# A change to a kernel

A Trainium2 kernel in raw Bass. Each change is traced through the code before it is run; then its result is given, and at the end why.

## The inputs

From the reference program:

~~~python
kernel_name = 'mk_conv_attn_hybrid_d2_conv_nchw512_r4_a742fb'
~~~

The reference program's inputs, by name, type and shape:

~~~text
x: float32 [4, 128, 16, 16]
L0_conv_gn_g: float32 [128]
L0_conv_gn_b: float32 [128]
L0_conv_pin_w: float32 [128, 128]
L0_conv_pin_b: float32 [128]
L0_conv_ln1_g: float32 [128]
L0_conv_ln1_b: float32 [128]
L0_conv_vproj_w: float32 [128, 128]
L0_conv_vproj_b: float32 [128]
L0_conv_mvp_w: float32 [128, 128]
L0_conv_mvp_b: float32 [128]
L0_conv_soff_w: float32 [128, 128]
L0_conv_soff_b: float32 [128]
L0_conv_attw_w: float32 [128, 64]
L0_conv_attw_b: float32 [64]
L0_conv_mop_w: float32 [128, 128]
L0_conv_mop_b: float32 [128]
L0_conv_dout_w: float32 [128, 128]
L0_conv_dout_b: float32 [128]
L0_conv_ln3_g: float32 [128]
L0_conv_ln3_b: float32 [128]
L0_conv_geglu_w: float32 [128, 1024]
L0_conv_geglu_b: float32 [1024]
L0_conv_dense_w: float32 [512, 128]
L0_conv_dense_b: float32 [128]
L0_conv_pout_w: float32 [128, 128]
L0_conv_pout_b: float32 [128]
L1_attn_wq: float32 [128, 128]
L1_attn_wk: float32 [128, 128]
L1_attn_wv: float32 [128, 128]
L1_attn_wproj: float32 [128, 128]
L1_ffn_gate_weight: float32 [16, 128]
L1_ffn_w1: float32 [16, 512, 128]
L1_ffn_w2: float32 [16, 128, 512]
~~~

## The kernel

This version passes the check below. Parts that the changes do not touch are left out, as marked.

~~~python
from contextlib import ExitStack
import concourse.bass as bass
from concourse import mybir
ALU = mybir.AluOpType
ACT = mybir.ActivationFunctionType
AX_X = mybir.AxisListType.X
F32 = mybir.dt.float32
BF16 = mybir.dt.bfloat16
F32R = mybir.dt.float32r
U32 = mybir.dt.uint32
I32 = mybir.dt.int32
P = 128
B, C, HW = 4, 128, 256
T = B * HW
TILES = T // P
HALF = T // 2
NH, DH, NP = 8, 16, 8
HP = NH * NP
GROUPS = 8
NK = 3
# ... lines 21 to 25 left out
E, TOPK, F = 16, 2, 512
FT = F // P
GE = 4
EPS = 1e-5
ROUND = 1.5 * 2 ** 23
def columns(**widths):
    at, where = 0, {}
    for name, n in widths.items():
# ... lines 34 to 40 stand in the diff
RAT, RTOTAL = columns(mvp_b=C, soff_b=2 * HP, attw_b=HP, pin_b=C, dout_b=C, pout_b=C)
def build(nc, x, weights, vectors, rows, w1_t, w2_t, out):
    with ExitStack() as ctx:
        def sb(name, shape, dt=F32):
            return ctx.enter_context(nc.sbuf_tensor(name, shape, dt))
        def sem(name):
            return ctx.enter_context(nc.semaphore(name))
        ps = ctx.enter_context(nc.psum_tensor("ps", [P, 8, 512], F32))
# ... lines 49 to 54 stand in the diff
        one_less_sq = sb("one_less_sq", [P, 1])
        expert_i = sb("expert_i", [P, E], I32)
# ... lines 57 to 60 left out
        one_c = sb("one_c", [P, 1])
        zero_c = sb("zero_c", [P, E])
        shift_c = sb("shift_c", [P, NK])
# ... lines 64 to 69 left out
        w_sb = sb("w_sb", [P, WTOTAL])
        v_sb = sb("v_sb", [P, VTOTAL])
        r_sb = sb("r_sb", [P, RTOTAL])
# ... lines 73 to 77 left out
        def W(name):
            a, b = WAT[name]
            return w_sb[:, a:b]
        def V(name, j=0):
            a, _ = VAT[name]
            return v_sb[:, a + j:a + j + 1]
        def R(name):
            a, b = RAT[name]
            return r_sb[:, a:b]
# ... lines 87 to 89 left out
        xn = sb("xn", [P, T])
        t0_k = tok("t0_k")
        nrm = tok("nrm")
        q_c = sb("q_c", [P, T])
        msda_c = xn
# ... lines 95 to 109 left out
        gn_g = sb("gn_g", [P, B, 2])
# ... lines 111 to 113 left out
        gn_shift = sb("gn_shift", [P, B])
        ln_st = sb("ln_st", [P, TILES, 6])
# ... lines 116 to 127 stand in the diff
        lmax = sb("lmax", [P, TILES * NH])
        lsum = sb("lsum", [P, TILES * NH])
        aw = sb("aw", [P, TILES * NH, NP])
        y_pos = sb("y_pos", [P, TILES, HP])
        y_half = sb("y_half", [P, TILES, HP])
        pair = sb("pair", [P, TILES, HP])
        pair_sq = sb("pair_sq", [P, TILES, HP])
        terms = sb("terms", [P, TILES, NH, 4, NP], BF16)
        y_rest = sb("y_rest", [P, TILES, HP])
# ... lines 137 to 143 stand in the diff
        val_p = [arena[:, hot_words + i * n_val // 2:hot_words + (i + 1) * n_val // 2].bitcast(BF16).rearrange(
            "r (b h k d) -> r b h k d", b=B, h=NH, k=NK) for i in range(PARTS)]
        at_r = hot_words + PARTS * n_val // 2
        val_r = arena[:, at_r:at_r + n_val].rearrange("r (b h k d) -> r b h k d", b=B, h=NH, k=NK)
# ... lines 148 to 172 left out
        chosen_t = pair[:, :, :].rearrange("e a b -> e (a b)").bitcast(BF16)
        gap = sb("gap", [P, TILES])
        e2 = sb("e2", [P, TILES])
        e2p = sb("e2p", [P, TILES])
# ... lines 177 to 183 stand in the diff
        z2_l = t0_k[:, :, :].rearrange("c t k -> c (t k)")
        silu_junk = y_half[:, :, :].bitcast(BF16).rearrange("f a b -> f (a b)")
        h_sum = sb("h_sum", [P, E, FT])
        h_mean = sb("h_mean", [P, 2, FT])
        h_col = sb("h_col", [P, 2, FT, E])
        y_mean = sb("y_mean", [E, P])
# ... lines 190 to 199 stand in the diff
        lns = {n: {k: sem(f"{n}_{k}") for k in ("var", "std", "rstd", "norm", "turned", "out")}
# ... lines 201 to 208 stand in the diff
            "msda_mm msda_c_ready out_mm t1_ready t1_mm t1_c_ready")
        gate_mm, lin_mm, gelu_ready, ff_ready, x1_mm, x1_ready = sems(
            "gate_mm lin_mm gelu_ready ff_ready x1_mm x1_ready")
        qk_mm, high_ready, qk_ready, v_mm, v_ready, v_zeroed, v_placed = sems(
            "qk_mm high_ready qk_ready v_mm v_ready v_zeroed v_placed")
        sc_mm, nmax_ready, nt_mm, nmax_t_ready, st_mm, prob_ready, pv_mm = sems(
# ... lines 215 to 220 left out
        z2_parted, w1h_ready, w1_parted, mb_mm, xm_ready, h_mm, h_used = sems(
            "z2_parted w1h_ready w1_parted mb_mm xm_ready h_mm h_used")
        hmean_ready, hcol_ready, y_mm, y_ready, moe_mm, y_out_ready = sems(
# ... lines 224 to 226 left out
        def four(t, h):
# ... lines 228 to 246 stand in the diff
            sp.dma_start(w2_sb, w2_t).then_inc(ld_w2, 16)
            with sp.Fori(0, E // 2 - 1) as i:
                for n in range(2):
                    sp.wait_ge(w1_parted, 2 * i + n + 1)
                    sp.dma_start(w1_sb[:, n, :], w1_t[bass.ds(2 * i + 2 + n, 1)].rearrange("e d f -> (e d) f")).then_inc(
# ... lines 252 to 258 left out
        def _(pool):
# ... lines 260 to 265 left out
            nc.gpsimd.affine_select(out=gm, in_=gm, compare_op=ALU.is_ge, fill=0.0, base=0,
                                    pattern=[[-per, GROUPS], [0, per]], channel_multiplier=1).then_inc(pool_step, 1)
            pool.wait_ge(pool_step, 3)
            nc.gpsimd.affine_select(out=gm, in_=gm, compare_op=ALU.is_ge, fill=0.0, base=per - 1,
                                    pattern=[[per, GROUPS], [0, per]], channel_multiplier=-1).then_inc(consts, 1)
            nc.gpsimd.affine_select(out=ident[:, :], in_=ident[:, :], compare_op=ALU.not_equal, fill=1.0,
                                    base=0, pattern=[[-1, P]], channel_multiplier=1).then_inc(consts, 1)
            nc.gpsimd.iota(row_i[:, :], pattern=[[0, 1]], base=0, channel_multiplier=1).then_inc(consts, 1)
# ... lines 274 to 280 stand in the diff
            for k, (op, fill) in enumerate([(ALU.is_equal, 0.0), (ALU.not_equal, 1.0), (ALU.not_equal, 1.0)]):
# ... lines 282 to 287 stand in the diff
                pool.wait_ge(v_zeroed, slot + 1)
                for i in range(4):
                    nc.gpsimd.memset(v_wide[:, slot, :, i::4, 32 * i + AD:32 * i + AD + 1], 1.0)
            def place_values(b, slot):
                for i in range(4):
                    ins = nc.gpsimd.tensor_tensor(
# ... lines 294 to 311 left out
            with pool.Fori(0, E // 2) as i:
                for n in range(2):
                    pool.wait_ge(ld_w1[n], 16 * i + 16)
                    pool.wait_ge(h_mm, 2 * FT * i + FT * n + FT)
                    nc.gpsimd.tensor_tensor(w1_h[:, n, :], w1_sb[:, n, :],
                                            one_c[:, 0:1].to_broadcast([P, F]), ALU.mult).then_inc(w1h_ready, 1)
                    pool.wait_ge(w1h_ready, 2 * i + n + 1)
# ... lines 319 to 324 stand in the diff
                for h in range(2):
                    act.wait_ge(s["var"], h + 1)
                    nc.scalar.activation(ln_std[:, 4 * h:4 * h + 4], ln_mv[:, 4 * h:4 * h + 4, 1], ACT.Sqrt,
                                         bias=eps_c[:, 0:1]).then_inc(s["std"], 1)
            def ln_out(s, bank, dst, gain=1.0, bias=0.0):
                for h in range(2):
                    act.wait_ge(s["turned"], 4 * (h + 1))
                    nc.scalar.activation(half(dst, h), ps[:, bank + h, :], ACT.Identity,
                                         scale=gain, bias=bias).then_inc(s["out"], 1)
# ... lines 334 to 373 stand in the diff
            ln_std_of(lns["ln3"])
            ln_out(lns["ln3"], 4, hn, V("ln3_g"), V("ln3_b"))
# ... lines 376 to 395 left out
            def exp_scores(b, h):
                act.wait_ge(st_mm, AH * b + h + 1)
                act.wait_ge(pv_mm, AH * b + h + 1)
                nc.scalar.activation(prob_t[:, h % 2, :], ps[:, 2 + h % 2, :], ACT.Exp).then_inc(prob_ready, 1)
            def attend(b, slot, last):
                for h in range(AH):
                    exp_scores(b, h)
                    if h in (0, 1) and not last:
                        for n in (2 * h, 2 * h + 1):
# ... lines 405 to 411 stand in the diff
                act.wait_ge(v_mm, 4 * (h + 1))
                nc.scalar.activation(v_k[:, 4 * h:4 * h + 4, :].rearrange("k t c -> k (t c)"), ps[:, 2 + h, :], ACT.Copy).then_inc(v_ready, 1)
            with act.Fori(0, B // 2 - 1) as i:
# ... lines 415 to 438 left out
        def _(dve):
            count = [0]
            def link(ins):
                count[0] += 1
                ins.then_inc(dve_step, 1)
                dve.wait_ge(dve_step, count[0])
            def ln_stats(s, src, h):
                for t in range(4 * h, 4 * h + 4):
                    ins = nc.vector.bn_stats(ln_st[:, t, :], src[:, t, :])
                link(ins)
                for t in range(4 * h, 4 * h + 4):
                    ins = nc.vector.bn_aggr(ln_mv[:, t, :], ln_st[:, t, :])
                ins.then_inc(s["var"], 1)
            def ln_apply(s, src):
                for h in range(2):
                    dve.wait_ge(s["std"], h + 1)
                    nc.vector.reciprocal(ln_rstd[:, 4 * h:4 * h + 4], ln_std[:, 4 * h:4 * h + 4]).then_inc(s["rstd"], 1)
                    dve.wait_ge(s["rstd"], h + 1)
                    dve.wait_ge(s["var"], h + 1)
                    for t in range(4 * h, 4 * h + 4):
                        nc.vector.tensor_scalar(nrm[:, t, :], src[:, t, :], ln_mv[:, t, 0:1], ln_rstd[:, t:t + 1],
                                                ALU.subtract, ALU.mult).then_inc(s["norm"], 1)
# ... lines 461 to 468 left out
            link(ins)
            for b in range(B):
                ins = nc.vector.bn_aggr(gn_mv[:, b, :], gn_st[:, b, :])
            link(ins)
# ... lines 473 to 484 stand in the diff
            for b in range(B):
# ... lines 486 to 508 stand in the diff
            for n, scale in enumerate((AD ** -0.5, 1.0)):
                low = row_group[:, n + 1:n + 2]
# ... lines 511 to 552 stand in the diff
            link(nc.vector.tensor_reduce(l3, logits, AX_X, ALU.max))
            nc.vector.tensor_tensor(a4, logits, l3.unsqueeze(3).to_broadcast([P, TILES, NH, NP]),
# ... lines 555 to 564 stand in the diff
            link(nc.vector.tensor_tensor(aw[:, :, :], aw[:, :, :],
# ... lines 566 to 575 stand in the diff
                    for c in range(2):
                        dve.wait_ge(g_ready, 4 * i + 2 * u + c + 1 + G_CREDIT)
                        dve.wait_ge(prod_free, 4 * i + 2 * u + c + 1)
                        g = ps[:, 4 + 2 * c:6 + 2 * c, 0:NP * NK * DH].rearrange("q b (n d) -> q b n d", d=DH)
                        w = wk3[:, 4 * c + u:4 * c + u + 3:2, bass.ds(i * NP, NP), :].rearrange("q b p k -> q b (p k)")
                        nc.vector.tensor_tensor(prod[:, c, :, :, :], g,
                                                w.unsqueeze(3).to_broadcast([P, 2, NP * NK, DH]),
                                                ALU.mult).then_inc(g_free, 1)
                    for c in range(2):
                        dve.wait_ge(g_free, 4 * i + 2 * u + c + 1 + FREE_CREDIT)
                        nc.vector.tensor_reduce(msda[:, 4 * c + u:4 * c + u + 3:2, bass.ds(i, 1), :].rearrange(
                                                    "q b h d -> q b (h d)"),
# ... lines 588 to 594 stand in the diff
                dve.wait_ge(t0_ready, 3 + h)
                nc.vector.tensor_tensor(t1_k[:, 4 * h:4 * h + 4, :], psum4(2 + h), t0_k[:, 4 * h:4 * h + 4, :],
                                        ALU.add).then_inc(t1_ready, 1)
# ... lines 598 to 633 left out
            def attend(b, slot, last):
# ... lines 635 to 643 left out
                dve.wait_ge(inv_ready, b + 1)
# ... lines 645 to 651 stand in the diff
                row_max(0, h)
            max_rows(0, 0)
            with dve.Fori(0, B // 2 - 1) as i:
# ... lines 655 to 670 left out
            nc.vector.tensor_tensor(gap[:, :], top[:, :, 1], top[:, :, 0], ALU.subtract).then_inc(gap_ready, 1)
            for t in range(TILES):
                ins = nc.vector.max_index(top_i[:, t, :], top[:, t, :], lg[:, t, :])
            link(ins)
            link(nc.vector.tensor_copy(top_f[:, :, :], top_i[:, :, 0:TOPK]))
            ex = expert_f[:, :].unsqueeze(1).to_broadcast([P, TILES, E])
# ... lines 677 to 683 stand in the diff
            nc.vector.memset(lmax[:, 0:1], 0.0).then_inc(h_mm, H_CREDIT)
            nc.vector.memset(lmax[:, 1:2], 0.0).then_inc(h_used, FREE_CREDIT)
# ... lines 686 to 736 left out
        def _(pe):
            def turn(s, bank):
                for t in range(TILES):
                    pe.wait_ge(s["norm"], t + 1)
                    nc.tensor.transpose(ps[:, bank + t // 4, P * (t % 4):P * (t % 4) + P], nrm[:, t, :],
                                        ident[:, :]).then_inc(s["turned"], 1)
            def tile_of(bank, t):
                return ps[:, bank + t // 4, P * (t % 4):P * (t % 4) + P]
# ... lines 745 to 789 stand in the diff
                for p in (2 * c, 2 * c + 1):
                    ins = nc.tensor.matmul(ps[:, 2 * (c % 2) + p % 2, :],
                                           sel[:, bass.ds(i % 4, 1), p, :].rearrange("k h j -> k (h j)"),
                                           terms_t[:, bass.ds(i // 4, 1), u * HALF:(u + 1) * HALF].rearrange(
                                               "k g q -> k (g q)"))
                ins.then_inc(dist_mm, 1)
            def gather(i, u, b):
# ... lines 797 to 800 left out
                for p in range(NP):
                    for s in range(PARTS):
                        rhs = val_p[s][:, b, bass.ds(i, 1), :, :].rearrange("r h k d -> r (h k d)")
                        ins = nc.tensor.matmul(ps[:, 4 + b, p * NK * DH:(p + 1) * NK * DH], hot[:, u, p, b, :], rhs,
                                               start=(s == 0), stop=(s == PARTS - 1))
                if b % 2:
                    ins.then_inc(g_ready, 1)
# ... lines 808 to 823 stand in the diff
            for t in range(TILES):
                nc.tensor.matmul(tile_of(2, t), q_c[:, t * P:(t + 1) * P], W("dout"), start=(t % 4 == 0), stop=False,
                                 skip_group_check=True)
            for t in range(TILES):
                if t == 0:
                    pe.wait_ge(prod_free, 4 * NH + FREE_CREDIT)
                nc.tensor.transpose(tile_of(0, t), msda[:, t, :, :].rearrange("q h d -> q (h d)"),
# ... lines 831 to 837 stand in the diff
                nc.tensor.transpose(tile_of(6, t), t1_k[:, t, :], ident[:, :]).then_inc(t1_mm, 1)
            turn(lns["ln3"], 4)
# ... lines 840 to 855 left out
                nc.tensor.matmul(tile_of(4, t), t1_c[:, cols], W("pout"), start=False, stop=False)
# ... lines 857 to 934 left out
            pe.wait_ge(lns["lna"]["out"], 2)
            for n in range(4):
# ... lines 937 to 943 stand in the diff
            pe.wait_ge(v_ready, 2)
# ... lines 945 to 959 left out
            for t in range(TILES):
                pe.wait_ge(x2_ready, t // 4 + 1)
                nc.tensor.transpose(tile_of(6, t), x2_k[:, t, :], ident[:, :]).then_inc(x2_mm, 1)
            for t in range(TILES):
                pe.wait_ge(lns["lnf"]["out"], t // 4 + 1)
# ... lines 965 to 971 stand in the diff
            pe.wait_ge(x2_c_ready, 2)
            for t in range(TILES):
                ins = nc.tensor.matmul(ps[:, 7, 0:E], ones_mean[:, :], chosen[:, t, :], start=(t == 0), stop=(t == TILES - 1))
# ... lines 975 to 1042 left out
    soff_b = L("soff_b").reshape(HP, 2).transpose(1, 0).reshape(2 * HP)
# ... lines 1044 to 1052 left out
        weights=np.concatenate([parts[n] for n in WAT], axis=1),
# ... lines 1054 to 1068 left out
~~~

## The check

Each version is built for the chip and then run in the instruction-level simulator with its race detector on. The run must end, and the outputs must be finite and agree with the reference within bounds. A version can fail by a data race, a semaphore race, a deadlock, NaN or inf, wrong values, a read of memory that it has not written, or a refusal by the build. The simulator fills memory that was never written with NaN and refuses most reads of bytes that still belong to an earlier tile.

## Change 1, to the kernel above

~~~diff
--- before.py
+++ after.py
@@ -34,7 +34,7 @@
         where[name] = (at, at + n)
         at += n
     return where, at
-WAT, WTOTAL = columns(pin=C, vprojT=C, mvp=C, soff=2 * HP, attw=HP, mopT=C, dout=C,
+WAT, WTOTAL = columns(pin=C, vprojT=C, mvp=C, mopT=C, dout=C, soff=2 * HP, attw=HP,
                       geglu=2 * GE * P, denseT=GE * P, pout=C, wq=AH * HROWS, wk=AH * HROWS, wv=C, wproj=C, gate=E)
 VAT, VTOTAL = columns(gn_g=1, gn_b=1, ln1_g=1, ln1_b=1, vproj_b=1, mop_b=1,
                       ln3_g=1, ln3_b=1, geglu_b=2 * GE, dense_b=1)
@@ -49,6 +49,7 @@
         ones_mean = sb("ones_mean", [P, P])
         ident = sb("ident", [P, P])
         ident_b = sb("ident_b", [P, P], BF16)
+        ident_less = sb("ident_less", [P, P])
         group_mean = sb("group_mean", [P, P])
         row_i = sb("row_i", [P, 1], I32)
         row_f = sb("row_f", [P, 1])
@@ -116,12 +117,13 @@
         ln_mv = sb("ln_mv", [P, TILES, 2])
         ln_std = sb("ln_std", [P, TILES])
         ln_rstd = sb("ln_rstd", [P, TILES])
-        w_val = sb("w_val", [P, P])
-        w_out = sb("w_out", [P, P])
+        fused = sb("fused", [P, 4, P])
+        w_val = fused[:, 0, :]
+        w_out = fused[:, 1, :]
         w_dp = sb("w_dp", [P, GE, P])
         bias_c = sb("bias_c", [P, 3, P])
-        b_val = sb("b_val", [P, P])
-        b_out = sb("b_out", [P, P])
+        b_val = fused[:, 2, :]
+        b_out = fused[:, 3, :]
         b_dp = sb("b_dp", [P, P])
         proj = sb("proj", [P, TILES, 3 * HP])
         hat_x = sb("hat_x", [P, TILES, HP])
@@ -137,7 +139,6 @@
         hat_y = sb("hat_y", [P, NK, TILES, HP])
         wk3 = sb("wk3", [P, TILES, HP, NK])
         terms_t = sb("terms_t", [P, 2, T], BF16)
-        val = sb("val", [P, B, NH, NK, DH])
         n_val = B * NH * NK * DH
         hot_words = 2 * NP * HALF // 2
         hot = arena[:, 0:hot_words].bitcast(BF16).rearrange("r (u p b q) -> r u p b q", u=2, p=NP, b=B)
@@ -177,7 +178,7 @@
         rw1 = sb("rw1", [P, TILES])
         rw2 = sb("rw2", [P, TILES])
         route = sb("route", [P, TILES, E])
-        route_t = val[0:E, :, :, :, :].rearrange("e b h k d -> e (b h k d)")[:, 0:T]
+        route_t = terms[0:E, :, :, :, :].rearrange("e t h c p -> e (t h c p)").bitcast(F32)
         cnt = sb("cnt", [P, E])
         inv_cnt = sb("inv_cnt", [P, E])
         z2_h = nrm[:, :, :].rearrange("c t k -> c (t k)")
@@ -190,10 +191,11 @@
         def sems(names):
             return [sem(n) for n in names.split()]
         ld_x = [sem(f"ld_x{b}") for b in range(B)]
-        ld_v, ld_r, ld_wa, ld_wb, ld_w2 = sems("ld_v ld_r ld_wa ld_wb ld_w2")
+        ld_v, ld_r, ld_wa, ld_wb, ld_wc, ld_w2 = sems("ld_v ld_r ld_wa ld_wb ld_wc ld_w2")
         ld_w1 = sems("ld_w1_even ld_w1_odd")
         stored, pool_step, dve_step, consts, sel_ready, dve_consts = sems(
             "stored pool_step dve_step consts sel_ready dve_consts")
+        bias_ready, = sems("bias_ready")
         gn_moments, gn_grouped, gn_varied, gn_stded, xn_ready = sems(
             "gn_moments gn_grouped gn_varied gn_stded xn_ready")
         pin_mm, t0_ready, fuse_mm, fuse_ready = sems("pin_mm t0_ready fuse_mm fuse_ready")
@@ -201,8 +203,8 @@
                for n in ("ln1", "ln3", "lna", "lnf")}
         proj_mm, proj_ready, val_mm, val_ready, val_p0, val_r1, val_p1 = sems(
             "proj_mm proj_ready val_mm val_ready val_p0 val_r1 val_p1")
-        logit_sub, logit_exp, x_abs, hat_x_ready, rest_ready, y_abs, hat_y_ready = sems(
-            "logit_sub logit_exp x_abs hat_x_ready rest_ready y_abs hat_y_ready")
+        y_halved, pair_ready, sq_ready, logit_sub, logit_exp, x_sided, hat_x_ready, rest_ready, y_sided, hat_y_ready = sems(
+            "y_halved pair_ready sq_ready logit_sub logit_exp x_sided hat_x_ready rest_ready y_sided hat_y_ready")
         terms_ready, terms_mm, terms_t_ready, wk3_ready = sems("terms_ready terms_mm terms_t_ready wk3_ready")
         dist_mm, hot_ready, g_ready, g_free, prod_free = sems("dist_mm hot_ready g_ready g_free prod_free")
         msda_mm, msda_c_ready, out_mm, t1_ready, t1_mm, t1_c_ready = sems(
@@ -228,19 +230,24 @@
             return t[:, 4 * h:4 * h + 4, :].rearrange("k t c -> k (t c)")
         def rows4(t):
             return t.unsqueeze(1).to_broadcast([P, 4, P])
+        def proj_ps(h):
+            return ps[:, 4 * h:4 * h + 2, :].rearrange("k a (t n) -> k (a t) n", t=2)[:, :, 0:3 * HP]
+        def val_ps(b):
+            return ps[:, (6, 7, 2, 3)[b], 0:NK * C]
         def psum4(bank):
             return ps[:, bank, :].rearrange("k (t c) -> k t c", t=4)
         HOT_CREDIT, G_CREDIT, FREE_CREDIT, H_CREDIT, Y_CREDIT, O_CREDIT = 2, 3, 2, 2 * FT, 2, 1
         block = ctx.enter_context(nc.Block())
         @block.sync
         def _(sp):
-            a = WAT["attw"][1]
+            a, b1 = WAT["mvp"][1], WAT["attw"][1]
             for b in range(B):
                 sp.dma_start(x_sb[:, b * HW:(b + 1) * HW], x[b]).then_inc(ld_x[b], 16)
             sp.dma_start(v_sb[:, :], vectors).then_inc(ld_v, 16)
             sp.dma_start(w_sb[:, 0:a], weights[:, 0:a]).then_inc(ld_wa, 16)
             sp.dma_start(r_sb[:, :], rows.to_broadcast([P, RTOTAL])).then_inc(ld_r, 16)
-            sp.dma_start(w_sb[:, a:], weights[:, a:]).then_inc(ld_wb, 16)
+            sp.dma_start(w_sb[:, a:b1], weights[:, a:b1]).then_inc(ld_wb, 16)
+            sp.dma_start(w_sb[:, b1:], weights[:, b1:]).then_inc(ld_wc, 16)
             for n in range(2):
                 sp.dma_start(w1_sb[:, n, :], w1_t[n]).then_inc(ld_w1[n], 16)
             sp.wait_ge(g_ready, 4 * NH + G_CREDIT)
@@ -274,7 +281,10 @@
             nc.gpsimd.iota(expert_i[:, :], pattern=[[1, E]], base=0, channel_multiplier=0).then_inc(consts, 1)
             nc.gpsimd.iota(own_i[:, :, :], pattern=[[1, E], [-1, E]], base=0, channel_multiplier=0).then_inc(consts, 1)
             nc.gpsimd.memset(terms[:, :, :, :, :], 0.0).then_inc(consts, 1)
-            nc.gpsimd.memset(val[:, :, :, :, :], 0.0).then_inc(consts, 1)
+            nc.gpsimd.affine_select(out=ident_less[:, :], in_=one_c[:, 0:1].to_broadcast([P, P]), compare_op=ALU.is_equal,
+                                    fill=0.0, base=0, pattern=[[-1, P]], channel_multiplier=1).then_inc(pool_step, 1)
+            pool.wait_ge(pool_step, 4)
+            nc.gpsimd.memset(ident_less[:, P - 1:P], 0.0).then_inc(consts, 1)
             s3 = sel[:, :, :, :].rearrange("k h p j -> k (h p) j")
             nc.gpsimd.iota(s3, pattern=[[0, 4 * NP], [-2, P]], base=0, channel_multiplier=0,
                            allow_small_or_imprecise_dtypes=True).then_inc(sel_ready, 1)
@@ -282,6 +292,19 @@
                 pool.wait_ge(sel_ready, k + 1)
                 nc.gpsimd.affine_select(out=sel[:, :, :, :], in_=sel[:, :, :, :], compare_op=op, fill=fill, base=-NP * k,
                                         pattern=[[-32, 4], [-1, NP], [0, P]], channel_multiplier=1).then_inc(sel_ready, 1)
+            def hat(out, at, k, spare, sided, ready, n):
+                nc.gpsimd.tensor_scalar(out, at, -1.0, 1.0 + k, ALU.mult, ALU.add)
+                nc.gpsimd.tensor_scalar(spare, at, 1.0 - k, None, ALU.add).then_inc(sided, 1)
+                pool.wait_ge(sided, n + 1)
+                nc.gpsimd.tensor_tensor(out, out, spare, ALU.min).then_inc(ready, 1)
+            pool.wait_ge(proj_ready, 4)
+            hat(hat_x[:, :, :], proj[:, :, 0:HP], 0, hat_y[:, 0, :, :], x_sided, hat_x_ready, 0)
+            pool.wait_ge(hat_x_ready, 1)
+            pool.wait_ge(rest_ready, 1)
+            for k in range(NK):
+                hat(hat_y[:, k, :, :], y_rest[:, :, :], k, hat_y[:, k + 1, :, :] if k + 1 < NK else y_half[:, :, :],
+                    y_sided, hat_y_ready, k)
+                pool.wait_ge(hat_y_ready, k + 1)
             pool.wait_ge(x1_mm, TILES)
             for slot in range(2):
                 nc.gpsimd.memset(v_wide[:, slot, :, :, :], 0.0).then_inc(v_zeroed, 1)
@@ -319,6 +342,7 @@
                     nc.gpsimd.tensor_tensor(w1_l[:, n, :], w1_sb[:, n, :], w1_h[:, n, :].bitcast(F32),
                                             ALU.subtract).then_inc(w1_parted, 1)
         CONSTS = 7
+        VALUE_ORDER = (2, 3, 0, 1)
         @block.scalar
         def _(act):
             def ln_std_of(s):
@@ -334,40 +358,54 @@
             act.wait_ge(dve_consts, 1)
             act.wait_ge(gn_varied, 1)
             nc.scalar.activation(gn_std[:, :], gn_var[:, :], ACT.Sqrt, bias=eps_c[:, 0:1]).then_inc(gn_stded, 1)
+            for h in range(2):
+                act.wait_ge(pin_mm, 4 * (h + 1))
+                nc.scalar.activation(four(t0_k, h), ps[:, h, :], ACT.Copy).then_inc(t0_ready, 1)
             ln_std_of(lns["ln1"])
+            act.wait_ge(fuse_mm, 1)
+            nc.scalar.activation(fused[:, :, :].rearrange("c n k -> c (n k)"), ps[:, 4, :], ACT.Copy).then_inc(fuse_ready, 1)
+            act.wait_ge(fuse_mm, 2)
+            nc.scalar.activation(w_dp[:, :, :].rearrange("c n k -> c (n k)"), ps[:, 5, :], ACT.Copy).then_inc(fuse_ready, 1)
+            nc.scalar.activation(b_dp[:, :], ps[:, 6, 0:P], ACT.Copy).then_inc(fuse_ready, 1)
             act.wait_ge(ld_v, 16)
             ln_out(lns["ln1"], 2, q_c, V("ln1_g"), V("ln1_b"))
-            act.wait_ge(proj_ready, TILES)
-            nc.scalar.activation(hat_x[:, :, :], proj[:, :, 0:HP], ACT.Abs).then_inc(x_abs, 1)
-            act.wait_ge(x_abs, 1)
-            nc.scalar.activation(hat_x[:, :, :], hat_x[:, :, :], ACT.Relu, scale=-1.0, bias=1.0).then_inc(hat_x_ready, 1)
-            act.wait_ge(val_ready, B * NK)
-            nc.scalar.activation(val_p[0], val[:, :, :, :, :], ACT.Copy).then_inc(val_p0, 1)
+            for h in range(2):
+                act.wait_ge(proj_mm, 4 * (h + 1))
+                for j in range(2):
+                    t = 4 * h + 2 * j
+                    nc.scalar.activation(proj[:, t:t + 2, :], proj_ps(h)[:, 2 * j:2 * j + 2, :], ACT.Copy).then_inc(
+                        proj_ready, 1)
+            act.wait_ge(pair_ready, 1)
+            nc.scalar.activation(pair_sq[:, :, :], pair[:, :, :], ACT.Square).then_inc(sq_ready, 1)
+            def value_rows(s, b):
+                return s[:, b, :, :, :].rearrange("r h k d -> r k h d")
+            def first_part(n, b):
+                act.wait_ge(val_mm, n + 1)
+                nc.scalar.activation(value_rows(val_p[0], b), val_ps(b).rearrange("r (k h d) -> r k h d", k=NK, h=NH),
+                                     ACT.Copy).then_inc(val_p0, 1)
+            for n, b in enumerate(VALUE_ORDER[:3]):
+                first_part(n, b)
             for g in range(2):
                 act.wait_ge(terms_mm, TILES * (g + 1))
-                nc.scalar.activation(terms_t[:, g, :], ps[:, 3 + g, :].bitcast(BF16), ACT.Copy).then_inc(terms_t_ready, 1)
-            act.wait_ge(rest_ready, 1)
-            for k in range(NK):
-                nc.scalar.activation(hat_y[:, k, :, :], y_rest[:, :, :], ACT.Abs,
-                                     bias=shift_c[:, k:k + 1]).then_inc(y_abs, 1)
-            for k in range(NK):
-                act.wait_ge(y_abs, k + 1)
-                nc.scalar.activation(hat_y[:, k, :, :], hat_y[:, k, :, :], ACT.Relu,
-                                     scale=-1.0, bias=1.0).then_inc(hat_y_ready, 1)
-            act.wait_ge(val_r1, 1)
-            nc.scalar.activation(val_p[1], val_r, ACT.Copy).then_inc(val_p1, 1)
-            act.wait_ge(logit_sub, 1)
-            nc.scalar.activation(aw[:, :, :], aw[:, :, :], ACT.Exp).then_inc(logit_exp, 1)
-            def one_hots(i, u):
+                nc.scalar.activation(terms_t[:, g, :], ps[:, g, :].bitcast(BF16), ACT.Copy).then_inc(terms_t_ready, 1)
+            first_part(3, VALUE_ORDER[3])
+            def one_hots(i, u, which=range(NP // 2)):
                 act.wait_ge(g_ready, 4 * i + 2 * u + 1)
-                for c in range(NP // 2):
+                for c in which:
                     act.wait_ge(dist_mm, 8 * i + 4 * u + c + 1)
                     nc.scalar.activation(hot[:, u, 2 * c:2 * c + 2, :, :],
                                          ps[:, 2 * (c % 2):2 * (c % 2) + 2, :].rearrange("r p (b q) -> r p b q", b=B),
                                          ACT.Relu, scale=-1.0, bias=one_less_sq[:, 0:1]).then_inc(hot_ready, 1)
-            with act.Fori(0, NH) as i:
-                for u in range(2):
-                    one_hots(i, u)
+            one_hots(0, 0, range(0, 2))
+            act.wait_ge(val_r1, B)
+            nc.scalar.activation(val_p[1], val_r, ACT.Copy).then_inc(val_p1, 1)
+            one_hots(0, 0, range(2, 4))
+            act.wait_ge(logit_sub, 1)
+            nc.scalar.activation(aw[:, :, :], aw[:, :, :], ACT.Exp).then_inc(logit_exp, 1)
+            with act.Fori(0, NH - 1) as i:
+                one_hots(i, 1)
+                one_hots(i + 1, 0)
+            one_hots(NH - 1, 1)
             for h in range(2):
                 act.wait_ge(msda_mm, 4 * (h + 1))
                 nc.scalar.activation(half(msda_c, h), ps[:, h, :], ACT.Copy).then_inc(msda_c_ready, 1)
@@ -405,7 +443,7 @@
                             high_parts(b + 1, 1 - slot, n)
                 act.wait_ge(pv_mm, AH * b + AH + FREE_CREDIT)
                 nc.scalar.activation(o_raw, ps[:, 4, :], ACT.Copy).then_inc(o_raw_ready, 1)
-            act.wait_ge(dve_consts, 6)
+            act.wait_ge(dve_consts, 2)
             for n in range(4):
                 high_parts(0, 0, n)
             for h in range(2):
@@ -473,12 +511,16 @@
             link(nc.vector.tensor_tensor(gn_sq[:, :], gn_mv[:, :, 0], gn_mv[:, :, 0], ALU.mult))
             nc.vector.tensor_tensor(gn_mv[:, :, 1], gn_mv[:, :, 1], gn_sq[:, :], ALU.add).then_inc(gn_moments, 1)
             dve.wait_ge(gn_grouped, 1)
-            link(nc.vector.tensor_copy(gn_g[:, :, :], ps[:, 0, 0:2 * B].rearrange("c (b m) -> c b m", b=B)))
+            link(nc.vector.tensor_copy(gn_g[:, :, :], ps[:, 7, 0:2 * B].rearrange("c (b m) -> c b m", b=B)))
             link(nc.vector.tensor_tensor(gn_sq[:, :], gn_g[:, :, 0], gn_g[:, :, 0], ALU.mult))
             nc.vector.tensor_tensor(gn_var[:, :], gn_g[:, :, 1], gn_sq[:, :], ALU.subtract).then_inc(gn_varied, 1)
+            dve.wait_ge(ld_v, 16)
+            dve.wait_ge(dve_consts, 1)
+            for n, name in enumerate(("vproj_b", "mop_b", "dense_b")):
+                nc.vector.tensor_scalar(bias_c[:, n, :], ones_mean[:, :], float(P), V(name),
+                                        ALU.mult, ALU.mult).then_inc(bias_ready, 1)
             dve.wait_ge(gn_stded, 1)
             link(nc.vector.reciprocal(gn_std[:, :], gn_std[:, :]))
-            dve.wait_ge(ld_v, 16)
             link(nc.vector.tensor_scalar(gn_scale[:, :], gn_std[:, :], V("gn_g"), None, ALU.mult))
             link(nc.vector.tensor_tensor(gn_sq[:, :], gn_g[:, :, 0], gn_scale[:, :], ALU.mult))
             link(nc.vector.tensor_scalar(gn_shift[:, :], gn_sq[:, :], -1.0, V("gn_b"), ALU.mult, ALU.add))
@@ -486,23 +528,13 @@
                 cols = slice(b * HW, (b + 1) * HW)
                 nc.vector.tensor_scalar(xn[:, cols], x_sb[:, cols], gn_scale[:, b:b + 1], gn_shift[:, b:b + 1],
                                         ALU.mult, ALU.add).then_inc(xn_ready, 1)
-            for n, name in enumerate(("vproj_b", "mop_b", "dense_b")):
-                nc.vector.tensor_scalar(bias_c[:, n, :], ones_mean[:, :], float(P), V(name),
-                                        ALU.mult, ALU.mult).then_inc(dve_consts, 1)
-            dve.wait_ge(ld_r, 16)
-            for h in range(2):
-                dve.wait_ge(pin_mm, 4 * (h + 1))
-                nc.vector.tensor_tensor(t0_k[:, 4 * h:4 * h + 4, :], psum4(h), rows4(R("pin_b")), ALU.add).then_inc(t0_ready, 1)
-                dve.wait_ge(t0_ready, h + 1)
-                ln_stats(lns["ln1"], t0_k, h)
             dve.wait_ge(consts, CONSTS)
             nc.vector.tensor_copy(ident_b[:, :], ident[:, :])
             nc.vector.tensor_copy(expert_f[:, :], expert_i[:, :])
             nc.vector.tensor_scalar(own_f[:, :, :], own_i[:, :, :], 0.0, None, ALU.is_equal)
             link(nc.vector.tensor_copy(row_f[:, :], row_i[:, :]))
             link(nc.vector.tensor_tensor(one_less_sq[:, :], row_f[:, :], row_f[:, :], ALU.mult))
-            nc.vector.tensor_scalar(one_less_sq[:, :], one_less_sq[:, :], -1.0, 1.0, ALU.mult, ALU.add).then_inc(dve_consts, 1)
-            ln_apply(lns["ln1"], t0_k)
+            nc.vector.tensor_scalar(one_less_sq[:, :], one_less_sq[:, :], -1.0, 1.0, ALU.mult, ALU.add)
             link(nc.vector.tensor_reduce(row_groups[:, :, :], ident[:, :].rearrange("p (u g i) -> p u g i", u=2, g=4),
                                          AX_X, ALU.add))
             link(nc.vector.tensor_tensor(row_group[:, :], row_groups[:, 0, :], row_groups[:, 1, :], ALU.add))
@@ -511,42 +543,41 @@
                 nc.vector.tensor_scalar(raw_by[:, n:n + 1], low, scale, None, ALU.mult)
                 nc.vector.tensor_scalar(high_by[:, n:n + 1], low, -2.0 * scale, scale, ALU.mult, ALU.add)
             nc.vector.tensor_copy(pick[:, :], ident[0:AH, 0:AH]).then_inc(dve_consts, 1)
-            dve.wait_ge(fuse_mm, 1)
-            nc.vector.tensor_copy(w_val[:, :], ps[:, 4, 0:128]).then_inc(fuse_ready, 1)
-            nc.vector.tensor_copy(w_out[:, :], ps[:, 4, 128:256]).then_inc(fuse_ready, 1)
-            nc.vector.tensor_tensor(b_val[:, :], ps[:, 4, 256:384], R("mvp_b"), ALU.add).then_inc(fuse_ready, 1)
-            nc.vector.tensor_tensor(b_out[:, :], ps[:, 4, 384:512], R("dout_b"), ALU.add).then_inc(fuse_ready, 1)
-            nc.vector.tensor_copy(w_dp[:, :, :], psum4(5)).then_inc(fuse_ready, 1)
-            nc.vector.tensor_tensor(b_dp[:, :], ps[:, 6, 0:128], R("pout_b"), ALU.add).then_inc(fuse_ready, 1)
-            for t in range(TILES):
-                dve.wait_ge(proj_mm, 2 * (t // 2) + 2)
-                nc.vector.tensor_tensor(proj[:, t, :], ps[:, 4 + t // 2, 256 * (t % 2):256 * (t % 2) + 3 * HP],
-                                        r_sb[:, RAT["soff_b"][0]:RAT["attw_b"][1]], ALU.add).then_inc(proj_ready, 1)
-            dve.wait_ge(proj_ready, TILES)
-            link(nc.vector.tensor_scalar(y_half[:, :, :], proj[:, :, HP:2 * HP], 0.5, (HW - 3) / 4, ALU.mult, ALU.add))
+            nc.vector.memset(gap[:, 0:1], 0.0).then_inc(hot_ready, HOT_CREDIT)
+            nc.vector.memset(gap[:, 1:2], 0.0).then_inc(g_ready, G_CREDIT)
+            nc.vector.memset(gap[:, 2:3], 0.0).then_inc(g_free, FREE_CREDIT)
+            nc.vector.memset(gap[:, 3:4], 0.0).then_inc(prod_free, FREE_CREDIT)
+            for h in range(2):
+                dve.wait_ge(pin_mm, 4 * (h + 1))
+                ln_stats(lns["ln1"], ps[:, 0:2, :].rearrange("k a (t c) -> k (a t) c", c=C), h)
+            dve.wait_ge(t0_ready, 2)
+            ln_apply(lns["ln1"], t0_k)
+            for h in range(2):
+                tiles = slice(4 * h, 4 * h + 4)
+                dve.wait_ge(proj_mm, 4 * (h + 1))
+                nc.vector.tensor_scalar(y_half[:, tiles, :], proj_ps(h)[:, :, HP:2 * HP], 0.5, (HW - 3) / 4,
+                                        ALU.mult, ALU.add).then_inc(y_halved, 1)
+            dve.wait_ge(y_halved, 2)
             link(nc.vector.tensor_scalar(y_half[:, :, :], y_half[:, :, :], 0.0, float(HW // 2 - 1), ALU.max, ALU.min))
-            link(nc.vector.tensor_scalar(pair[:, :, :], y_half[:, :, :], ROUND, -ROUND, ALU.add, ALU.add))
+            nc.vector.tensor_scalar(pair[:, :, :], y_half[:, :, :], ROUND, -ROUND, ALU.add, ALU.add).then_inc(pair_ready, 1)
             def by_head(t):
                 return t[:, :, :].rearrange("q t (h p) -> q t h p", p=NP)
-            link(nc.vector.tensor_tensor(pair_sq[:, :, :], pair[:, :, :], pair[:, :, :], ALU.mult))
+            dve.wait_ge(pair_ready, 1)
+            link(nc.vector.tensor_tensor(terms[:, :, :, 1, :], by_head(pair), by_head(pair), ALU.mult))
             nc.vector.tensor_copy(terms[:, :, :, 0, :], by_head(pair))
-            link(nc.vector.tensor_copy(terms[:, :, :, 1, :], by_head(pair_sq)))
+            dve.wait_ge(sq_ready, 1)
             nc.vector.tensor_tensor(terms[:, :, :, 2, :], by_head(pair_sq), terms[:, :, :, 1, :],
                                     ALU.subtract).then_inc(terms_ready, 1)
-            for n in range(B * NK):
-                b, k = n // NK, n % NK
-                rows_k = P if k < 2 else P - 1
-                dve.wait_ge(val_mm, 4 * (n // 4) + 4)
-                nc.vector.tensor_tensor(val[0:rows_k, b, :, k, :],
-                                        ps[0:rows_k, n // 4, 128 * (n % 4):128 * (n % 4) + 128].rearrange(
-                                            "p (h d) -> p h d", h=NH),
-                                        b_val[0:rows_k, :].rearrange("p (h d) -> p h d", h=NH),
-                                        ALU.add).then_inc(val_ready, 1)
+            dve.wait_ge(proj_ready, 4)
             link(nc.vector.tensor_scalar(y_pos[:, :, :], proj[:, :, HP:2 * HP], 1.0, (HW - 1) / 2, ALU.mult, ALU.add))
             nc.vector.scalar_tensor_tensor(out=y_rest[:, :, :], in0=pair[:, :, :], scalar=-2.0, in1=y_pos[:, :, :],
                                            op0=ALU.mult, op1=ALU.add).then_inc(rest_ready, 1)
-            dve.wait_ge(val_p0, 1)
-            nc.vector.tensor_tensor(val_r, val[:, :, :, :, :], val_p[0], ALU.subtract).then_inc(val_r1, 1)
+            for n, b in enumerate(VALUE_ORDER):
+                dve.wait_ge(val_p0, n + 1)
+                nc.vector.tensor_tensor(val_r[:, b, :, :, :].rearrange("r h k d -> r k h d"),
+                                        val_ps(b).rearrange("r (k h d) -> r k h d", k=NK, h=NH),
+                                        val_p[0][:, b, :, :, :].rearrange("r h k d -> r k h d"),
+                                        ALU.subtract).then_inc(val_r1, 1)
             logits = proj[:, :, 2 * HP:].rearrange("q t (h p) -> q t h p", p=NP)
             l3 = lmax[:, :].rearrange("q (t h) -> q t h", h=NH)
             a4 = aw[:, :, :].rearrange("q (t h) p -> q t h p", h=NH)
@@ -555,10 +586,6 @@
                                     ALU.subtract).then_inc(logit_sub, 1)
             dve.wait_ge(val_p1, 1)
             nc.vector.tensor_tensor(val_p[2], val_r, val_p[1], ALU.subtract).then_inc(val_p1, 1)
-            nc.vector.memset(gap[:, 0:1], 0.0).then_inc(hot_ready, HOT_CREDIT)
-            nc.vector.memset(gap[:, 1:2], 0.0).then_inc(g_ready, G_CREDIT)
-            nc.vector.memset(gap[:, 2:3], 0.0).then_inc(g_free, FREE_CREDIT)
-            nc.vector.memset(gap[:, 3:4], 0.0).then_inc(prod_free, FREE_CREDIT)
             dve.wait_ge(logit_exp, 1)
             link(nc.vector.tensor_reduce(lsum[:, :], aw[:, :, :], AX_X, ALU.add))
             link(nc.vector.reciprocal(lsum[:, :], lsum[:, :]))
@@ -566,10 +593,12 @@
                                          lsum[:, :].unsqueeze(2).to_broadcast([P, TILES * NH, NP]), ALU.mult))
             dve.wait_ge(hat_x_ready, 1)
             flat = aw[:, :, :].rearrange("q (t h) p -> q t (h p)", h=NH)
-            link(nc.vector.tensor_tensor(hat_x[:, :, :], hat_x[:, :, :], flat, ALU.mult))
+            link(nc.vector.scalar_tensor_tensor(out=hat_x[:, :, :], in0=hat_x[:, :, :], scalar=0.0, in1=flat,
+                                                op0=ALU.max, op1=ALU.mult))
             for k in range(NK):
                 dve.wait_ge(hat_y_ready, k + 1)
-                nc.vector.tensor_tensor(wk3[:, :, :, k], hat_x[:, :, :], hat_y[:, k, :, :], ALU.mult).then_inc(wk3_ready, 1)
+                nc.vector.scalar_tensor_tensor(out=wk3[:, :, :, k], in0=hat_y[:, k, :, :], scalar=0.0, in1=hat_x[:, :, :],
+                                               op0=ALU.max, op1=ALU.mult).then_inc(wk3_ready, 1)
             dve.wait_ge(wk3_ready, NK)
             with dve.Fori(0, NH) as i:
                 for u in range(2):
@@ -588,7 +617,7 @@
                                                 prod[:, c, :, :, :].rearrange("q b n d -> q b d n"),
                                                 AX_X, ALU.add).then_inc(prod_free, 1)
             for h in range(2):
-                nc.vector.tensor_tensor(t0_k[:, 4 * h:4 * h + 4, :], t0_k[:, 4 * h:4 * h + 4, :], rows4(b_out[:, :]),
+                nc.vector.tensor_tensor(t0_k[:, 4 * h:4 * h + 4, :], t0_k[:, 4 * h:4 * h + 4, :], rows4(b_out),
                                         ALU.add).then_inc(t0_ready, 1)
             for h in range(2):
                 dve.wait_ge(out_mm, 4 * (h + 1))
@@ -645,7 +674,7 @@
                 nc.vector.tensor_tensor(o_tok[:, bass.ds(2 * b, 2), :, :], o_ps[:, :, :, 0:AD],
                                         inv_sum[:, :, :].unsqueeze(3).to_broadcast([P, 2, AH, AD]),
                                         ALU.mult).then_inc(o_ready, 1)
-            dve.wait_ge(dve_consts, 6)
+            dve.wait_ge(dve_consts, 2)
             for n in range(4):
                 parts(0, 0, n)
             for h in range(AH):
@@ -677,7 +706,7 @@
             nc.vector.tensor_tensor(oh1[:, :, :], ex, top_f[:, :, 0:1].to_broadcast([P, TILES, E]), ALU.is_equal)
             link(nc.vector.tensor_tensor(oh2[:, :, :], ex, top_f[:, :, 1:2].to_broadcast([P, TILES, E]), ALU.is_equal))
             link(nc.vector.tensor_tensor(chosen[:, :, :], oh1[:, :, :], oh2[:, :, :], ALU.add))
-            dve.wait_ge(pool_step, 4)
+            dve.wait_ge(pool_step, 5)
             nc.vector.tensor_copy(chosen_b[:, :, 0:E], chosen[:, :, :]).then_inc(route_ready, 1)
             dve.wait_ge(rt_mm, TILES)
             nc.vector.tensor_copy(chosen_t[:, :], ps[:, 5, :].bitcast(BF16)).then_inc(route_t_ready, 1)
@@ -745,45 +774,72 @@
             pe.wait_ge(dve_consts, 1)
             pe.wait_ge(consts, CONSTS)
             pe.wait_ge(gn_moments, 1)
-            nc.tensor.matmul(ps[:, 0, 0:2 * B], group_mean[:, :],
+            nc.tensor.matmul(ps[:, 7, 0:2 * B], group_mean[:, :],
                              gn_mv[:, :, :].rearrange("c b m -> c (b m)")).then_inc(gn_grouped, 1)
+            pe.wait_ge(ld_r, 16)
+            for h in range(2):
+                nc.tensor.matmul(ps[:, h, :], ident[:, :], rows4(R("pin_b")), start=True, stop=False, skip_group_check=True)
             pe.wait_ge(ld_wa, 16)
             pe.wait_ge(ld_wb, 16)
             nc.tensor.matmul(ps[:, 4, 0:128], W("vprojT"), W("mvp"))
             nc.tensor.matmul(ps[:, 4, 128:256], W("mopT"), W("dout"))
+            pe.wait_ge(bias_ready, 3)
+            for n, (w, b) in enumerate((("mvp", "mvp_b"), ("dout", "dout_b"))):
+                o = ps[:, 4, 256 + n * P:256 + (n + 1) * P]
+                nc.tensor.matmul(o, bias_c[:, n, :], W(w), start=True, stop=False)
+                ins = nc.tensor.matmul(o, ident[:, :], R(b), start=False, stop=True)
+            ins.then_inc(fuse_mm, 1)
+            for t in range(TILES):
+                pe.wait_ge(xn_ready, t // 2 + 1)
+                nc.tensor.matmul(tile_of(0, t), xn[:, t * P:(t + 1) * P], W("pin"), start=False, stop=True,
+                                 skip_group_check=True).then_inc(pin_mm, 1)
+            pe.wait_ge(ld_wc, 16)
             for j in range(GE):
                 nc.tensor.matmul(ps[:, 5, j * P:(j + 1) * P], W("denseT")[:, j * P:(j + 1) * P], W("pout"))
-            for t in range(TILES):
-                pe.wait_ge(xn_ready, t // 2 + 1)
-                nc.tensor.matmul(tile_of(0, t), xn[:, t * P:(t + 1) * P], W("pin")).then_inc(pin_mm, 1)
-            pe.wait_ge(dve_consts, 4)
-            nc.tensor.matmul(ps[:, 4, 256:384], bias_c[:, 0, :], W("mvp"))
-            nc.tensor.matmul(ps[:, 4, 384:512], bias_c[:, 1, :], W("dout"))
-            nc.tensor.matmul(ps[:, 6, 0:128], bias_c[:, 2, :], W("pout")).then_inc(fuse_mm, 1)
+            nc.tensor.matmul(ps[:, 6, 0:P], bias_c[:, 2, :], W("pout"), start=True, stop=False)
+            nc.tensor.matmul(ps[:, 6, 0:P], ident[:, :], R("pout_b"), start=False, stop=True).then_inc(fuse_mm, 1)
+            soff_attw = w_sb[:, WAT["soff"][0]:WAT["attw"][1]]
+            r_proj = r_sb[:, RAT["soff_b"][0]:RAT["attw_b"][1]].unsqueeze(1).to_broadcast([P, 2, 3 * HP])
+            def proj_bias(h):
+                for j in range(2):
+                    nc.tensor.matmul(proj_ps(h)[:, 2 * j:2 * j + 2, :], ident[:, :], r_proj, start=True, stop=False,
+                                     skip_group_check=True)
+            pe.wait_ge(t0_ready, 2)
+            pe.wait_ge(lns["ln1"]["var"], 2)
+            proj_bias(0)
             turn(lns["ln1"], 2)
-            pe.wait_ge(fuse_ready, 6)
-            soff_attw = w_sb[:, WAT["soff"][0]:WAT["attw"][1]]
+            pe.wait_ge(fuse_ready, 2)
+            proj_bias(1)
             for t in range(TILES):
                 pe.wait_ge(lns["ln1"]["out"], t // (TILES // 2) + 1)
-                nc.tensor.matmul(ps[:, 4 + t // 2, 256 * (t % 2):256 * (t % 2) + 3 * HP], q_c[:, t * P:(t + 1) * P],
-                                 soff_attw).then_inc(proj_mm, 1)
-            for n in range(B * NK):
-                b, k = n // NK, n % NK
-                rows_k = P if k < 2 else P - 1
-                first = b * HW + k
-                nc.tensor.matmul(ps[0:rows_k, n // 4, 128 * (n % 4):128 * (n % 4) + 128],
-                                 q_c[:, first:first + 2 * rows_k - 1:2], w_val[:, :]).then_inc(val_mm, 1)
+                nc.tensor.matmul(proj_ps(t // 4)[:, t % 4, :], q_c[:, t * P:(t + 1) * P], soff_attw,
+                                 start=False, stop=True, skip_group_check=True).then_inc(proj_mm, 1)
+            def values(b):
+                o = val_ps(b).rearrange("r (k c) -> r k c", k=NK)
+                nc.tensor.matmul(o[:, 0:2, :], ident[:, :], b_val.unsqueeze(1).to_broadcast([P, 2, P]),
+                                 start=True, stop=False, skip_group_check=True)
+                nc.tensor.matmul(o[:, 2, :], ident_less[:, :], b_val, start=False, stop=False, skip_group_check=True)
+                for k in range(NK):
+                    rows_k = P if k < 2 else P - 1
+                    first = b * HW + k
+                    ins = nc.tensor.matmul(o[0:rows_k, k, :], q_c[:, first:first + 2 * rows_k - 1:2], w_val,
+                                           start=False, stop=True, skip_group_check=True)
+                ins.then_inc(val_mm, 1)
+            pe.wait_ge(fuse_ready, 3)
+            for b in VALUE_ORDER[:3]:
+                values(b)
             pe.wait_ge(terms_ready, 1)
-            pe.wait_ge(dve_consts, 5)
+            pe.wait_ge(proj_ready, 4)
+            pe.wait_ge(dve_consts, 2)
             for g in range(2):
                 for n in range(TILES):
                     t = 2 * (n % B) + n // B
-                    nc.tensor.transpose(ps[:, 3 + g, 64 * n:64 * n + 64].bitcast(BF16),
+                    nc.tensor.transpose(ps[:, g, 64 * n:64 * n + 64].bitcast(BF16),
                                         terms[:, t, 4 * g:4 * g + 4, :, :].rearrange("q h c p -> q (h c p)"),
                                         ident_b[:, :]).then_inc(terms_mm, 1)
+            values(VALUE_ORDER[3])
             pe.wait_ge(terms_t_ready, 2)
             pe.wait_ge(sel_ready, 4)
-            pe.wait_ge(val_ready, B * NK)
             pe.wait_ge(g_ready, G_CREDIT)
             def distances(i, u, c):
                 pe.wait_ge(hot_ready, 8 * i + 4 * u + c + 1)
@@ -808,16 +864,16 @@
             def sample(i, last):
                 for c in range(NP // 2):
                     distances(i, 1, c)
-                    if c == 0 and isinstance(i, int) and i == 0:
-                        pe.wait_ge(val_p1, 2)
                     gather(i, 0, c)
                 for c in range(NP // 2):
                     if not last:
                         distances(i + 1, 0, c)
                     gather(i, 1, c)
+            for c in range(NP // 2):
+                if c == 1:
+                    pe.wait_ge(val_r1, 2)
+                distances(0, 0, c)
             pe.wait_ge(val_p1, 2)
-            for c in range(NP // 2):
-                distances(0, 0, c)
             with pe.Fori(0, NH - 1) as i:
                 sample(i, False)
             sample(NH - 1, True)
@@ -831,7 +887,7 @@
                                     ident[:, :]).then_inc(msda_mm, 1)
             for t in range(TILES):
                 pe.wait_ge(msda_c_ready, t // 4 + 1)
-                nc.tensor.matmul(tile_of(2, t), msda_c[:, t * P:(t + 1) * P], w_out[:, :], start=False, stop=True,
+                nc.tensor.matmul(tile_of(2, t), msda_c[:, t * P:(t + 1) * P], w_out, start=False, stop=True,
                                  skip_group_check=True).then_inc(out_mm, 1)
             for t in range(TILES):
                 pe.wait_ge(t1_ready, t // 4 + 1)
@@ -937,7 +993,7 @@
                 project(0, n)
             for t in range(TILES):
                 nc.tensor.matmul(tile_of(2, t), z1[:, t * P:(t + 1) * P], W("wv")).then_inc(v_mm, 1)
-            pe.wait_ge(dve_consts, 6)
+            pe.wait_ge(dve_consts, 2)
             for h in range(AH):
                 scores(0, 0, h)
             turn_max(0)
@@ -965,7 +1021,7 @@
                 ins = nc.tensor.matmul(ps[:, 4, t * E:(t + 1) * E], z2[:, t * P:(t + 1) * P], W("gate"))
             ins.then_inc(lg_mm, 1)
             pe.wait_ge(route_ready, 1)
-            pe.wait_ge(pool_step, 4)
+            pe.wait_ge(pool_step, 5)
             for t in range(TILES):
                 nc.tensor.transpose(ps[:, 5, 64 * t:64 * t + 64].bitcast(BF16), chosen_b[:, t, :],
                                     ident_b[:, :]).then_inc(rt_mm, 1)
~~~

### Trace

1. Inventory, in diff order.
 - WAT order: pin, vprojT, mvp, mopT, dout, soff, attw, then the rest.
 - New `ident_less`; `fused` replaces w_val, w_out, b_val, b_out; `val` is gone; `route_t` aliases `terms`.
 - New semaphores: ld_wc, bias_ready, y_halved, pair_ready, sq_ready, x_sided, y_sided.
 - `proj_ps(h)` is banks 0,1 or 4,5; `val_ps(b)` is banks 6,7,2,3.
 - Sync: three weight loads.
 - Pool: `ident_less`, and the hats moved from ACT.
 - ACT: copies of t0, fused, w_dp, b_dp, proj; Square; per-batch `first_part`; one_hots rotated.
 - DVE: gn group in bank 7, biases earlier, LN stats from PSUM, credits earlier, `val_r` per batch.
 - PE: biases enter through identity matmuls; new order of values, terms, distances.
 - dve_consts 6 becomes 2; pool_step 4 becomes 5.

2. Weights. `soff` and `attw` stay adjacent, so `soff_attw` is still 192 columns, and the host concatenates `for n in WAT`. The three DMAs cover [0,mvp end), [.., attw end), the rest. PE waits ld_wa and ld_wb before the mvp, mopT and dout products, and ld_wc before denseT and pout. Later PE readers inherit ld_wc.

3. Space. `val` freed 4*8*3*16*4 = 6144 bytes a partition; `ident_less` costs 512. `terms` holds 8*8*4*8 = 2048 bf16, which is 1024 F32 = T, so `route_t` fits. Whether hidden lines give `terms` a second late alias is not shown.

4. Pool constants. The `affine_select` keeps one_c where row equals column, zero elsewhere, and raises pool_step to 4; after `pool.wait_ge(pool_step, 4)` column 127 becomes 0. consts still counts gm, ident, row_i, expert_i, own_i, terms, ident_less: 7. The later pool_step waits become 5. Who writes `one_c`, and whether that write is ordered before this early Pool read, lies in left-out lines and stays undecided.

5. dve_consts. The old count was 1 + 3 biases + one_less_sq + pick = 6; now 1 + pick = 2. ACT's read of one_less_sq follows dist_mm, whose PE producer waited `dve_consts, 2`; the pick copy is issued after it on DVE with links between. Bias work has `bias_ready` 3, which PE waits.

6. Bank 4 accumulation. Two complete products, then columns 256:384 with start True then False, then 384:512 likewise. The Trainium skill's PSUM page says a first matmul clears bits over the whole bank. Does the second start harm the first group? That group has already received its second matmul, and data is not cleared. fuse_mm reaches 1 after it; ACT copies 512 columns in the order w_val, w_out, b_val, b_out. Banks 5 and 6 follow with fuse_mm 2.

7. t0. The pin_b matmul starts banks 0 and 1 over all 512 columns; the eight xn products add with start False. Identity times broadcast rows gives the bias. The output is 2-D and the moving operand [P,4,P]; both have 512 elements, and no printed line shows a check comparing ranks. `proj_bias(0)` overwrites banks 0,1 after t0_ready 2 (ACT read) and var 2 (DVE bn_stats read), so both readers are done.

8. proj. Each `proj_bias` matmul covers one bank: 2 tiles at stride 256, 192 columns each. proj matmuls add onto them. Banks 4,5 are reused after fuse_ready 2. At proj_mm 4 ACT copies `proj_ps(0)` while DVE reads its HP:2HP part; nothing orders these two reads. The same holds for t0 against bn_stats. No bytes are written, so no order of them changes a value; yet the skill says two engines reading one bank × quadrant at once do collide on silicon. Whether the check counts read against read is not stated. This is the one open hazard.

9. values. For each batch the first bias matmul starts the bank; k=2 uses ident_less with start False, and its cleared bits make it overwrite. Row 127 of k=2 receives 0, and the product covers 127 rows only, matching the old zeroed `val`. Banks 2,3 were freed by ln1 out 2, bank 6 by fuse_ready 3, bank 7 by the DVE gn_g copy that precedes xn_ready.

10. val parts. val_mm now rises once per batch. ACT waits n+1, DVE waits val_p0 n+1, then subtracts the same bank in r k h d order. These reads of one bank are ordered. ACT waits val_r1 4 before val_p[1]; DVE waits val_p1 1 before val_p[2]; PE waits 2 before gathering into banks 4 to 7.

11. terms. Banks 0,1 receive transposes after terms_ready (DVE finished y_halved) and proj_ready 4 (ACT finished). Pair is squared on DVE into terms[1] (linked) and on ACT into pair_sq; sq_ready closes the subtraction.

12. First distances. c=0 writes banks 0,1 after terms_t_ready 2. c=1 writes banks 2,3, holding batches 2 and 3, the first two in VALUE_ORDER; val_r1 2 says DVE has read them, and DVE followed ACT. c=2 needs hot_ready 3: credit 2 plus one ACT one-hot. c=3 needs 4.

13. Is there a cycle? ACT does first_part 2,3,0, then terms_t, then batch 1; PE issues values(1) before waiting terms_t_ready. ACT's one_hots 0 and 1 need only dist_mm 1 and 2 beside g_ready's credit; PE's c=1 needs val_r1 2, available from the first two parts. ACT then waits val_r1 4, which DVE reaches without ACT's later work. dist 2 and 3 do not need val_p1. No cycle appears.

14. Rotated loop. ACT at i=0 does (0,1) with g_ready 3 (the credit), then (1,0) with g_ready 5, met by gather(0,0). Middle i=3: (3,1) needs 15, met by 3 + 12. The loop ends at (7,0), and (7,1) stands alone. Credits stay ordered: ACT's hot_ready increments follow the g_ready credit, itself after the hot credit.

15. Pool hats. The minimum of 1+k−at and 1−k+at equals 1−|at−k|; DVE's `ALU.max` with 0 supplies the Relu. Spare for hat_x is hat_y[0], rewritten after hat_x_ready 1; spare for k is hat_y[k+1], rewritten after hat_y_ready k+1; for k=2 y_half, whose last DVE read precedes rest_ready. All operands are SBUF and each core reads its own partitions. hat_y's shift is taken as −k; shift_c's values are not printed.

16. Removed DVE waits. DVE reads b_out without fuse_ready, but it has waited proj_mm 8, whose PE followed fuse_ready 2. ld_r reaches DVE the same way. t0_ready 1 and 2 come from ACT, and DVE waits 2 before adding its own.

17. Weighing. No certain fault appears in the printed lines. The riskiest new access is PE's overwrite of banks 2,3 by distance c=1, closed by `pe.wait_ge(val_r1, 2)`. Residual doubts are the unordered ACT and DVE reads of banks 0,1,4,5 and the unseen writer of one_c; the reads would surface as a race. A pass is the likelier forecast.

Verdict before the run: it passes the check (chance of passing: 71 in 100).

### Result

The version was refused by the build.

~~~text
AssertionError: tensor_tensor on nc.gpsimd: min with in0 dt.float32, in1 dt.float32 and out dt.float32 has no Pool-engine datapath: with a floating-point out the Pool engine runs only pow, or add, subtract and mult on floating-point inputs (neuron-cc: NCC_IBIR766 "the Pool engine only supports pow/add/subtract/mult for float TensorTensor", or NCC_IXCG966 / NCC_IXCG083 when in0 is a 32- or 64-bit integer); use nc.vector.tensor_tensor
  line 1122, in kernel: build(nc, *args, out)
  line 265, in build: @block.gpsimd
  line 301, in _: hat(hat_x[:, :, :], proj[:, :, 0:HP], 0, hat_y[:, 0, :, :], x_sided, hat_x_ready, 0)
  line 299, in hat: nc.gpsimd.tensor_tensor(out, out, spare, ALU.min).then_inc(ready, 1)
~~~

## Trying a fix

The message refuses `nc.gpsimd.tensor_tensor(out, out, spare, ALU.min)`: both inputs and the output are float32, and the Pool engine's float tensor_tensor has only pow, add, subtract and mult. Its numbers are build lines: 299 is that line in `hat`, 301 the first call, for `hat_x`. The change set it off by moving the hats from ACT to Pool in this form; step 15 checked only arithmetic and buffers. The three `hat_y` calls share the line. The build had already passed both `tensor_scalar` lines. One repair is to put the four minima on an engine that has min, after `x_sided` or `y_sided` and before the spare is rewritten. DVE consumes the results, so it takes them and raises `hat_x_ready` and `hat_y_ready`, for which Pool already waits. Other printed Pool tensor_tensor operations use mult or subtract.

~~~diff
--- before.py
+++ after.py
@@ -296,6 +296,4 @@
                 nc.gpsimd.tensor_scalar(out, at, -1.0, 1.0 + k, ALU.mult, ALU.add)
                 nc.gpsimd.tensor_scalar(spare, at, 1.0 - k, None, ALU.add).then_inc(sided, 1)
-                pool.wait_ge(sided, n + 1)
-                nc.gpsimd.tensor_tensor(out, out, spare, ALU.min).then_inc(ready, 1)
             pool.wait_ge(proj_ready, 4)
             hat(hat_x[:, :, :], proj[:, :, 0:HP], 0, hat_y[:, 0, :, :], x_sided, hat_x_ready, 0)
@@ -592,4 +590,6 @@
             link(nc.vector.tensor_tensor(aw[:, :, :], aw[:, :, :],
                                          lsum[:, :].unsqueeze(2).to_broadcast([P, TILES * NH, NP]), ALU.mult))
+            dve.wait_ge(x_sided, 1)
+            nc.vector.tensor_tensor(hat_x[:, :, :], hat_x[:, :, :], hat_y[:, 0, :, :], ALU.min).then_inc(hat_x_ready, 1)
             dve.wait_ge(hat_x_ready, 1)
             flat = aw[:, :, :].rearrange("q (t h) p -> q t (h p)", h=NH)
@@ -597,4 +597,8 @@
                                                 op0=ALU.max, op1=ALU.mult))
             for k in range(NK):
+                dve.wait_ge(y_sided, k + 1)
+                nc.vector.tensor_tensor(hat_y[:, k, :, :], hat_y[:, k, :, :],
+                                        hat_y[:, k + 1, :, :] if k + 1 < NK else y_half[:, :, :],
+                                        ALU.min).then_inc(hat_y_ready, 1)
                 dve.wait_ge(hat_y_ready, k + 1)
                 nc.vector.scalar_tensor_tensor(out=wk3[:, :, :, k], in0=hat_y[:, k, :, :], scalar=0.0, in1=hat_x[:, :, :],
~~~

No min remains on Pool. DVE reads both sides after the second Pool write, and Pool rewrites each spare only after DVE's increment, so the counts stay 1 and 3. The new Pool-DVE handshake has no cycle, since `rest_ready` is raised before DVE waits for `x_sided`. No buffer or semaphore is added. The refusal came before the scalar, vector and tensor blocks were built, so a second fault there, such as the accumulation in shared banks, remains the main risk. Chance of passing: 66 in 100.

The patched version failed with a data race.

~~~text
PsumBankConflict: PSUM bank conflict (core 0): Activation READ(ps) and the earlier DVE READ(ps) both use PSUM bank 0, partitions 0-31, and nothing orders them: the earlier instruction is DVE instruction #51 and engine Activation is only synchronized with DVE instructions through #28. Two engines may not access one 2048-byte PSUM bank within the same 32-partition quadrant at the same time, reads included and whether or not their bytes overlap (here partitions 0-127 on DVE and 0-127 on Activation): the bank is one single-ported RAM per partition and the hardware does not arbitrate. On trn2 the NEFF runs to completion and NRT reports TRAINIUM_NC_ERROR_TYPE_PSUM_COLLISION (NRT_EXEC_COMPLETED_WITH_ERR, code 1004), a colliding read can return corrupted data and a colliding Activation or DVE write is mostly dropped; measured for every pairing of a PE write, an Activation read or write and a DVE read or write in one block, clean across quadrants and across banks. Order the two with a semaphore wait, or put them on different banks. (neuron-cc's scheduler fences such pairs, in a pass concourse
~~~

### A second try, on top of the first

The first fault is gone: the build passed, and a hidden one shows, which step 8 left open. ACT's first `t0_k` copy reads `ps[:, 0, :]` after `pin_mm` 4; DVE's `bn_stats` for h=0 reads bank 0 after the same count. Neither waits for the other, and the message counts reads. It names DVE #51 and synchronization through #28. The gap excludes `y_half`: before the projection copies ACT depends on `ln_apply`'s norms, directly in front of `y_half`. The `fused`-era move of the statistics to PSUM set it off. Bank 1 has the same slip, and so have the `proj` copies against `y_half` in banks 0, 1, 4 and 5. Each DVE read needs ACT's completion first; `t0_ready` and `proj_ready` already count it. The message's last sentence is cut.

~~~diff
--- before.py
+++ after.py
@@ -548,4 +548,5 @@
             for h in range(2):
                 dve.wait_ge(pin_mm, 4 * (h + 1))
+                dve.wait_ge(t0_ready, h + 1)
                 ln_stats(lns["ln1"], ps[:, 0:2, :].rearrange("k a (t c) -> k (a t) c", c=C), h)
             dve.wait_ge(t0_ready, 2)
@@ -554,4 +555,5 @@
                 tiles = slice(4 * h, 4 * h + 4)
                 dve.wait_ge(proj_mm, 4 * (h + 1))
+                dve.wait_ge(proj_ready, 2 * (h + 1))
                 nc.vector.tensor_scalar(y_half[:, tiles, :], proj_ps(h)[:, :, HP:2 * HP], 0.5, (HW - 3) / 4,
                                         ALU.mult, ALU.add).then_inc(y_halved, 1)
~~~

ACT raises `t0_ready` once per copied bank and `proj_ready` twice per half, so counts 1 and 2, then 2 and 4, place each DVE read after ACT's. ACT's copies need no DVE work behind the new waits, so no cycle appears. The value banks already have this order through `val_p0`. PE's reuse still waits for both readers. The remaining risk is a later conflict or a wrong value that the first report hid, including `one_c`'s unseen writer. Chance of passing: 77 in 100.

The patched version passed the check.

The run confirms that no refusal, conflict or deadlock remains in the check; the patched version was not run on a chip. No min remains on Pool and each bank-sharing DVE read now follows ACT's, so the patch cures both faults, though no hunk was tested alone. It gives up the minima on Pool, which now alternates with DVE for each `hat_y`, and the overlap of those ACT and DVE reads. ACT could instead wait for DVE's reads. Of the trace's steps before the weighing, step 8 alone left these reads open; step 7 treats only PE's later overwrite.

## Why change 1 failed

The deciding rule of the first fault is known only from the build's message: with a floating-point output, a Pool `tensor_tensor` runs pow, or add, subtract and mult on floating-point inputs. Before the change the hats ran on ACT as `ACT.Abs` and `ACT.Relu`, so no float minimum reached Pool.

The second fault falls under a rule that the Trainium skill's PSUM page also gives: two engines may not access one bank in the same 32-partition quadrant at once, reads included. Before the change DVE alone read `pin_mm`'s and `proj_mm`'s results out of PSUM; the change gave each a second reader on ACT.

On a chip. The build refuses this version, so no program exists and nothing reaches a chip.

The trace in hindsight. Step 15 missed the first fault. Its sentence "All operands are SBUF and each core reads its own partitions" tests memory and partitions, and the step leaves unchecked whether Pool has the operation. The printed code showed `ALU.min` on `F32` buffers; the limit itself is known only from the message. The other Pool `tensor_tensor` calls whose operation is printed use `ALU.mult` and `ALU.subtract`, so the float `ALU.min` was new among them.

Step 8 held on the reads: it named the unordered ACT and DVE reads and left open whether the check counts reads. Its sentence "This is the one open hazard" did not hold, since the float minimum was a fault too and step 4 had left the writer of `one_c` undecided. The run after the first try settled that it does, on bank 0. Step 17 listed those reads as a doubt and said that they would surface as a race, yet forecast a pass. Its other doubt, the writer of `one_c`, raised no report in the patched version.

To carry over. When elementwise work moves to the Pool engine, check the ALU operation and dtype of each `tensor_tensor` as well as its memory: by the message, a floating-point output allows only pow, or add, subtract and mult on floating-point inputs. When two engines access one PSUM bank in the same 32-partition quadrant, reads included and whichever bytes they touch, order the accesses or put them in different banks.
